# A change to a kernel

A Trainium2 kernel in raw Bass. Each change is traced through the code before it is run; then its result is given, and at the end why.

## The inputs

From the reference program:

~~~python
kernel_name = 'mk_adaln_d1_jaxref_r4_0fc955'
~~~

The reference program's inputs, by name, type and shape:

~~~text
L0_attn_x: float32 [2, 2048, 256]
L0_attn_ln_w: float32 [256]
L0_attn_ln_b: float32 [256]
L0_attn_f_W_in: float32 [1024, 256]
L0_attn_f_W_conv: float32 [512, 4]
L0_attn_f_b_conv: float32 [512]
L0_attn_f_W_x: float32 [48, 512]
L0_attn_f_W_dt: float32 [512, 16]
L0_attn_f_b_dt: float32 [512]
L0_attn_f_A_log: float32 [512, 16]
L0_attn_f_D: float32 [512]
L0_attn_f_W_out: float32 [256, 512]
L0_attn_b_W_in: float32 [1024, 256]
L0_attn_b_W_conv: float32 [512, 4]
L0_attn_b_b_conv: float32 [512]
L0_attn_b_W_x: float32 [48, 512]
L0_attn_b_W_dt: float32 [512, 16]
L0_attn_b_b_dt: float32 [512]
L0_attn_b_A_log: float32 [512, 16]
L0_attn_b_D: float32 [512]
L0_attn_b_W_out: float32 [256, 512]
L0_ffn_gate_w: float32 [8, 256]
L0_ffn_w1: float32 [8, 256, 256]
L0_ffn_b1: float32 [8, 256]
L0_ffn_w2: float32 [8, 256, 256]
L0_ffn_b2: float32 [8, 256]
L0_ffn_w3: float32 [8, 256, 256]
L0_ffn_b3: float32 [8, 256]
L0_ffn_sw1: float32 [512, 256]
L0_ffn_sw2: float32 [512, 256]
L0_ffn_sw3: float32 [256, 512]
L0_c: float32 [2, 256]
L0_wmod: float32 [256, 1536]
~~~

## The kernel

This version passes the check below. Parts that the changes do not touch are left out, as marked.

~~~python
from contextlib import ExitStack
import concourse.bass as bass
from concourse import mybir
ALU = mybir.AluOpType
ACT = mybir.ActivationFunctionType
AX_X = mybir.AxisListType.X
F32 = mybir.dt.float32
U32 = mybir.dt.uint32
I32 = mybir.dt.int32
P = 128
BATCH, SEQ, DM = 2, 2048, 256
DI = 2 * DM
DS = 16
DR = DM // 16
TAPS = 4
HALO = TAPS - 1
TB = 512
NBLK = BATCH * SEQ // TB
# ... lines 19 to 21 left out
NC = DI // P
GN = 4
NG = DS // GN
CH = P // GN
UNITS = NC * GN
STEPS = 2 * NBLK
ALL_UNITS = STEPS * UNITS
RING = 7
DBU = 3
# ... lines 31 to 39 left out
SPARE = NE * REGION
TOKENS = BATCH * SEQ
OUT_ROWS = TOKENS + 2 * NE * P
# ... lines 43 to 59 stand in the diff
def bank_uses():
    uses = [("turn", 0, 0), ("turn", 0, 1), ("x", 0, 0), ("x", 0, 1), ("conv", 0, 0), ("conv", 0, 1), ("x", 0, 2), ("x", 0, 3),
            ("conv", 0, 2), ("conv", 0, 3), ("xdbl", 0, 0)] + [("dt", 0, c) for c in range(NC)]
    uses += [("x", 1, 0), ("x", 1, 1), ("conv", 1, 0)]
    for q in range(STEPS):
# ... lines 65 to 70 left out
    uses += [("out", STEPS - 1, 0), ("out", STEPS - 1, 1)]
    return {use: n for n, use in enumerate(u for u in uses if 0 <= u[1] < STEPS)}
# ... lines 73 to 76 left out
def on_pool(U):
    return U % GN == GN - 1
# ... lines 79 to 86 left out
def mixer_and_experts(nc, A, out):
    with ExitStack() as top:
        sem = lambda name: top.enter_context(nc.semaphore(name))
        dram = lambda name, shape: nc.dram_tensor(name, shape, F32, kind="Internal").ap()
# ... lines 91 to 95 left out
        taps_dram = dram("taps_scratch", (2 * NC, P, TAPS * P))
# ... lines 97 to 99 left out
        psum = top.enter_context(nc.psum_tensor("psum", [P, 8, TB], F32))
        def pad_to(stack, address):
            if address > nc.sbuf_base:
                stack.enter_context(nc.sbuf_tensor(f"pad{address}", [P, (address - nc.sbuf_base) // 4], F32))
        keep = lambda name, shape, dt=F32: top.enter_context(nc.sbuf_tensor(name, shape, dt))
        ident = keep("ident", [P, P])
        mix = ExitStack()
        sb2 = lambda name, shape, dt=F32: mix.enter_context(nc.sbuf_tensor(name, shape, dt))
# ... lines 108 to 118 left out
        w_out = sb2("w_out", [P, 2, NC, DM])
        neg_a = sb2("neg_a", [P, 2, UNITS, NG])
# ... lines 121 to 129 left out
        sp_tmp = sb2("sp_tmp", [P, NC, TB])
        t_blk = sp_tmp[:, 0:2, :].rearrange("p a b -> p (a b)")
        x_dbl = sp_tmp[0:48, NC - 1, :]
        dt = sb2("dt", [P, NC, TB])
        dtu = dt
        with_decays = nc.sbuf_base
        dt_rep = sb2("dt_rep", [P, 2, GN, TB])
        dtu_rep = sb2("dtu_rep", [P, 1, TB])
        with_scans = nc.sbuf_base
        pre = ExitStack()
        sb1 = lambda name, shape, dt=F32: pre.enter_context(nc.sbuf_tensor(name, shape, dt))
        w_mod = sb1("w_mod", [P, 3, KD, 2 * DM])
        cT = sb1("cT", [P, KD, BATCH])
        c_wide = sb1("c_wide", [P, KD, BATCH, P])
        w_conv = sb1("w_conv", [P, 2, NC, TAPS])
        d_skip = sb1("d_skip", [P, 2, NC])
        mod_abs = sb1("mod_abs", [P, BATCH, DM])
# ... lines 147 to 152 stand in the diff
        minus_half = sb1("minus_half", [P, NT])
        minus_one = sb1("minus_one", [P, NT])
        minus_mean = sb1("minus_mean", [P, NBLK * NT])
        H = sb1("H", [P, NBLK * NT, DM])
        xn = sb1("xn", [P, 3, NT, DM])
        xnT_out = sb1("xnT_out", [P, 2, KD, TB])
        pre.close()
        dbu = sb2("dbu", [P, DBU, NG, TB])
        hst = sb2("hst", [P, RING, NG, TB])
        sz = sb2("sz", [P, NC, TB])
        b_rep[1] = sb2("b_rep1", [P, NG, TB])
        c_rep[1] = sb2("c_rep1", [P, NG, TB])
        mix.close()
        PS_A, PS_U, PS_Y, PS_P = 0, 4, 5, 6
# ... lines 167 to 170 left out
        before = sb3("before", [P, P])
# ... lines 172 to 251 left out
        w_loaded = sem("w_loaded")
        w_in_loaded = sem("w_in_loaded")
        w_late = sem("w_late")
        conv_loaded = sem("conv_loaded")
# ... lines 256 to 258 left out
        consts = sem("consts")
        same_set = sem("same_set")
        half_set = sem("half_set")
        taps_built = sem("taps_built")
        late_taps_built = sem("late_taps_built")
        taps_kept = [sem("taps_kept0"), sem("taps_kept1")]
        neg_a_done = sem("neg_a_done")
        diag_done = sem("diag_done")
        w_out_done = sem("w_out_done")
# ... lines 268 to 312 left out
        t_loaded = sem("t_loaded")
# ... lines 314 to 378 left out
        def take_bank(pe, kind, q, index):
            n = BANK_USE[kind, q, index]
# ... lines 381 to 383 left out
        def filled(eng, kind, q, index):
            n = BANK_USE[kind, q, index]
            eng.wait_ge(bank_full[n % 2], n // 2 + 1)
            return PS_P + n % 2, bank_free[n % 2]
        def drained(eng, kind, q, index):
# ... lines 389 to 395 stand in the diff
            else:
                eng.wait_ge(vector_mult_done, vector_mults(U))
        def dbu_free(eng, U):
            if U >= DBU:
                eng.wait_ge(scan_done, NG * (U - DBU + 1))
# ... lines 401 to 415 left out
        def _(sp):
# ... lines 417 to 421 left out
            for dst, name in ((w_conv, "w_conv"), (b_conv, "b_conv")):
                sp.dma_start(dst[:], A[name]).then_inc(conv_loaded, 16)
            for dst, name in ((ln_w, "ln_w"), (ln_b, "ln_b")):
                sp.dma_start(dst[:], A[name]).then_inc(ln_loaded, 16)
            sp.dma_start(w_in[:, 0], A["w_in"][:, 0]).then_inc(w_in_loaded, 16)
            load_x(1, SEG - 2, 2)
            for dst, name in ((w_x, "w_x"), (w_dt, "w_dt"), (b_dt, "b_dt"), (neg_a, "a_log"), (d_skip, "d_skip")):
                sp.dma_start(dst[:], A[name]).then_inc(w_loaded, 16)
            load_x(SEG, SEG, 3)
# ... lines 431 to 439 stand in the diff
            def block_of(q):
                i = q // 2
                return i if q % 2 == 0 else (i // SEG) * SEG + (SEG - 1 - i % SEG)
            def load_xnT(q):
                if q < 4:
                    for half in range(2):
                        sp.wait_ge(xnT_stored[half], 16 * NBLK // 2)
                filled(sp, "z", q - 2, 3)
# ... lines 448 to 473 left out
            def store_dt(q, c):
                sp.wait_ge(dt_done, NC * q + c + 1)
                if q >= 2:
                    sp.wait_ge(dt_loaded[c % 2], 16 * GN * ((NC * (q - 2) + c) // 2 + 1))
                sp.dma_start(dt_dram[q % 2, c].rearrange("j d t -> (j d) t"), dt[:, c, :]).then_inc(dt_stored, 16)
            def spread_dt(q, c):
                G = NC * q + c
                sp.wait_ge(dt_stored, 16 * (G + 1))
                if G >= 2:
                    sp.wait_ge(exp_done, NG * GN * (G - 1))
# ... lines 484 to 497 left out
            def load_sum(q):
# ... lines 499 to 502 left out
                sp.wait_ge(dt_done, NC * min(q + 1, STEPS - 1) + 2)
                sp.dma_start(t_blk, t_dram[block_of(q)]).then_inc(t_loaded, 16)
            def store_sum(q):
                for b in range(2):
                    drained(sp, "out", q, b)
# ... lines 508 to 522 stand in the diff
                if q + 1 < STEPS:
                    load_taps(q + 1, 2)
                    load_taps(q + 1, 3)
# ... lines 526 to 529 left out
                store_dt(q, 3)
# ... lines 531 to 533 left out
                if q + 2 < STEPS:
# ... lines 535 to 549 left out
            sp.wait_ge(xp_ready, 3 * NC * STEPS)
            sp.wait_ge(prod_done, UNITS * (STEPS - 1))
            sp.wait_ge(chunk_summed, NC * (STEPS - 1))
            sp.wait_ge(mod_stored, 16)
            for dst, name in ((gate, "gate"), (fmod, None)):
                sp.dma_start(dst[:], mod_dram if name is None else A[name]).then_inc(f_gate_loaded, 16)
# ... lines 556 to 564 left out
            for dst, name in ((sw1, "sw1"), (sw2, "sw2"), (sw3, "sw3")):
                sp.dma_start(dst[:], A[name]).then_inc(f_sw_loaded, 16)
# ... lines 567 to 575 left out
            sp.wait_ge(t_stored, 16 * STEPS)
            for dst, name in ((w13, "w13"), (b13, "b13"), (w2, "w2")):
                src = A[name].broadcast_to((P, A[name].shape[1])) if name == "b13" else A[name]
                sp.dma_start(dst[:].rearrange("p a b -> p (a b)"), src).then_inc(f_w_loaded, 16)
# ... lines 580 to 617 left out
        def _(pool):
            nc.gpsimd.memset(ident[:], 0.0).then_inc(consts, 1)
            nc.gpsimd.memset(same[:], 0.0).then_inc(same_set, 1)
            nc.gpsimd.memset(minus_half[:], -0.5).then_inc(half_set, 1)
            nc.gpsimd.memset(minus_one[:], -1.0).then_inc(half_set, 1)
            pool.wait_ge(consts, 1)
            nc.gpsimd.affine_select(out=ident[:], in_=ident[:], compare_op=ALU.not_equal, fill=1.0,
                                    base=0, pattern=[[-1, P]], channel_multiplier=1).then_inc(consts, 1)
            nc.gpsimd.memset(no_halo[:], 0.0).then_inc(zeroed, 1)
            for n, away in enumerate(range(-P + CH, P, CH)):
                pool.wait_ge(same_set, n + 1)
                nc.gpsimd.affine_select(out=same[:], in_=same[:], compare_op=ALU.not_equal, fill=1.0,
                                        base=away, pattern=[[-1, P]], channel_multiplier=1).then_inc(same_set, 1)
# ... lines 631 to 643 left out
            pool.wait_ge(consts, 2)
            pool.wait_ge(half_set, 2)
            pool.wait_ge(conv_loaded, 32)
# ... lines 647 to 655 left out
            def add_dt(q, c):
                part = LOG_PART if q > 0 else FIRST_LOG
                pool.wait_ge(sp_done, 2 * q + (1 if c < part[0].stop else 2))
                nc.gpsimd.tensor_tensor(dt[:, c, :], dt[:, c, :], sp_tmp[:, c, :], ALU.add).then_inc(dt_done, 1)
            def step_input(q, c):
                pool.wait_ge(dt_stored, 16 * (NC * q + c + 1))
                nc.gpsimd.tensor_tensor(dtu[:, c, :], dt[:, c, :], xc[:, q % 2, c, :], ALU.mult).then_inc(dtu_done, 1)
# ... lines 663 to 669 left out
            def weigh(U):
# ... lines 671 to 673 left out
                pool.wait_ge(scan_done, NG * (U + 1))
# ... lines 675 to 712 left out
                    nc.gpsimd.tensor_copy(carry[:], region_i[:]).then_inc(f_const, 1)
            def norm_power(p):
                pool.wait_ge(f_var, p + 1)
# ... lines 716 to 724 stand in the diff
                q, t = divmod(T, UNITS)
                ahead = q + 1 < STEPS
                if t % GN == 1:
                    multiply(T + 2)
                if ahead:
                    if t == 12:
                        add_dt(q + 1, 0)
                    if t == 13:
                        step_input(q + 1, 0)
                    if t == 14:
                        add_dt(q + 1, 1)
                if T > 0:
# ... lines 737 to 773 left out
            def tiles(s, r):
# ... lines 775 to 785 left out
                nc.gpsimd.indirect_dma_start(
                    out, bass.IndirectOffsetOnAxis(ap=target_u[:, r:r + 1], axis=0), yt[:, r % 4, :], None,
                    compute_op=ALU.add).then_inc(y_stored[r % 4], 16)
            tile_loop(pool, tiles)
        @block.scalar
        def _(act):
# ... lines 792 to 799 left out
            def copy_mod(b, j, parts):
                act.wait_ge(mod_full, mod_order(b, j) + 1)
                for n, add in enumerate(parts):
# ... lines 803 to 805 left out
                    if add:
                        nc.scalar.activation(out_, in_, ACT.Identity, bias=1.0).then_inc(mod_copied, 1)
                    else:
# ... lines 809 to 820 stand in the diff
            copy_mod(1, 2, (1, 0))
            def normalise(n):
                k = ORDER[n]
                act.wait_ge(h_done, NT * (n + 1))
                act.wait_ge(p1_shift, 2 * n + 2)
                if n >= 3:
                    act.wait_ge(xnT_full, KD * (n - 2))
                for tt in range(NT):
# ... lines 829 to 844 stand in the diff
                if n == 0:
                    bank, free = filled(act, "turn", 0, kd)
                else:
                    bank, free = turn_bank(n, kd), None
                if n >= 4 and kd == 0:
                    act.wait_ge(xnT_stored[n % 2], 16 * (n // 2))
                dst = xnT[:, n, kd, :] if n < 2 else xnT_out[:, n % 2, kd, :]
                nc.scalar.activation(dst, psum[:, bank, :], ACT.Identity, scale=ln_w[:, kd:kd + 1],
                                     bias=ln_b[:, kd:kd + 1]).then_inc(xnT_copied, 1)
                if n == 0:
                    act.wait_ge(xnT_copied, kd + 1)
                    act.sem_inc(free, 1)
            def keep_block(n):
                k = ORDER[n]
                act.wait_ge(h_done, NT * (n + 1))
                act.dma_start(t_dram[k], H[:, k * NT:(k + 1) * NT, :].rearrange("p t d -> p (t d)")
                              ).then_inc(h_stored, 16)
# ... lines 862 to 870 stand in the diff
                D = q % 2
                before, body, after = ((slice(0, HALO), slice(HALO, HALO + TB), slice(TB - HALO, TB)) if D == 0 else
                                       (slice(TB, TB + HALO), slice(0, TB), slice(0, HALO)))
                if k >= 2:
                    filled(act, "conv", *divmod(k - 2, NC))
                if q // 2 % SEG == 0:
                    nc.scalar.activation(xp[:, c % 2, before], no_halo[:], ACT.Copy).then_inc(xp_ready, 1)
                else:
                    act.wait_ge(xp_ready, 3 * (k - 2 * NC + 1))
                    nc.scalar.activation(xp[:, c % 2, before], halo[:, D, c, :], ACT.Copy).then_inc(xp_ready, 1)
                bank, free = filled(act, "x", q, c)
                nc.scalar.activation(xp[:, c % 2, body], psum[:, bank, :], ACT.Copy).then_inc(xp_ready, 1)
                act.wait_ge(xp_ready, 3 * k + 2)
                nc.scalar.activation(halo[:, D, c, :], xp[:, c % 2, body][:, after], ACT.Copy).then_inc(xp_ready, 1)
                act.sem_inc(free, 1)
            def copy_z(q, c):
                if c == 0 and q > 0:
                    filled(act, "out", q - 1, 1)
                if c == 0 and q == 0:
                    for half in range(2):
# ... lines 891 to 900 stand in the diff
                bank, free = filled(act, "conv", q, c)
                nc.scalar.activation(xc[:, q % 2, c, :], psum[:, bank, :], ACT.Identity,
                                     bias=b_conv[:, q % 2, c:c + 1]).then_inc(free, 1)
            def silu_xc(q):
# ... lines 905 to 910 stand in the diff
                nc.scalar.activation(x_dbl, psum[0:48, bank, :], ACT.Copy).then_inc(free, 1)
            def softplus(q, c):
                if q > 0:
                    act.wait_ge(u_full, vector_mults(UNITS * (q - 1) + GN * c + 2))
                    act.wait_ge(dtu_stored, 16 * (NC * (q - 1) + c + 1))
                if c == 0 and q >= 2:
                    act.wait_ge(t_stored, 16 * (q - 1))
                if c == NC - 1:
                    act.wait_ge(bc_stored, 16 * (q + 1))
                bank, free = filled(act, "dt", q, c)
                nc.scalar.activation(dt[:, c, :], psum[:, bank, :], ACT.Relu,
                                     bias=b_dt[:, q % 2, c:c + 1]).then_inc(sp_relu, 1)
                nc.scalar.activation(sp_tmp[:, c, :], psum[:, bank, :], ACT.Abs,
                                     bias=b_dt[:, q % 2, c:c + 1]).then_inc(free, 1)
                drained(act, "dt", q, c)
                nc.scalar.activation(sp_tmp[:, c, :], sp_tmp[:, c, :], ACT.Exp, scale=-1.0).then_inc(sp_exp, 1)
            def softplus_log(q, part):
                chunks = LOG_PART[part] if q > 0 else FIRST_LOG[part]
                act.wait_ge(sp_exp, NC * q + chunks.stop)
                nc.scalar.activation(sp_tmp[:, chunks, :], sp_tmp[:, chunks, :], ACT.Ln, bias=1.0
                                     ).then_inc(sp_done, 1)
            def save_state(U):
                q, u = divmod(U, UNITS)
                last = TB - 1 if q % 2 == 0 else 0
                act.wait_ge(scan_done, NG * (U + 1))
                nc.scalar.activation(state[:, q % 2, u, :, :], hst[:, U % RING, :, last:last + 1], ACT.Copy
                                     ).then_inc(state_saved, 1)
            def decay(U, i):
                q, u = divmod(U, UNITS)
                G, j = divmod(U, GN)
                K = NG * U + i
                if j == 0 and i == 0:
                    act.wait_ge(dt_loaded[G % 2], 16 * GN * (G // 2 + 1))
                if K >= 4:
                    act.wait_ge(scan_done, K - 3)
# ... lines 946 to 986 stand in the diff
                for n in range(NG):
# ... lines 988 to 995 stand in the diff
                        silu_z(q)
                    if ahead:
                        if (t, n) in CONV_AT:
                            copy_conv(q + 1, CONV_AT.index((t, n)))
                        if (t, n) == SILU_X_AT:
                            silu_xc(q + 1)
                        if (t, n) in XP_AT[2:]:
                            copy_xp(q + 1, XP_AT.index((t, n)))
                        if (t, n) == XDBL_AT:
                            copy_x_dbl(q + 1)
                        if (t, n) in DT_AT:
                            softplus(q + 1, DT_AT.index((t, n)))
# ... lines 1008 to 1011 left out
            act.wait_ge(scan_done, NG * ALL_UNITS)
            act.wait_ge(pool_mult_done, pool_mults(ALL_UNITS - 1))
            act.wait_ge(f_const, F_CONST)
            nc.scalar.activation(send[:].rearrange("p m t d -> p (m t d)"),
                                 no_halo[:, 0:1].broadcast_to((P, 4 * NT * ROW)), ACT.Copy).then_inc(trash_set, 1)
            act.wait_ge(trash_set, 1)
            nc.scalar.activation(trash[:, :, DM], trash_no[:], ACT.Copy).then_inc(trash_set, 1)
            def turned(n):
                if n >= 2:
                    act.wait_ge(s_u_full, NC * (n - 1))
                for kd in range(KD):
                    act.wait_ge(t_full[kd], n + 1)
                    nc.scalar.activation(h2T[:, n % 2, kd, :], psum[:, kd, :], ACT.Copy).then_inc(t_free[kd], 1)
            def exp_scores(p):
                n = TAKEN[p]
                act.wait_ge(f_shift, p + 1)
                nc.scalar.activation(score[:, rows_of(n), :], score[:, rows_of(n), :], ACT.Exp).then_inc(f_exp, 1)
# ... lines 1029 to 1033 left out
            def scale_tokens(p, k):
# ... lines 1035 to 1040 left out
                for tt in range(NT):
                    t = n * NT + tt
                    nc.scalar.activation(send[:, m % 4, tt, 0:DM], h2[:, t, :], ACT.Copy, scale=weight[:, k, t:t + 1]
                                         ).then_inc(scaled, 1)
                nc.scalar.activation(send[:, m % 4, :, DM], token_no[:, rows_of(n)], ACT.Copy).then_inc(scaled, 1)
# ... lines 1046 to 1053 stand in the diff
                exp_scores(n)
                if n > 0:
                    scale_tokens(n - 1, 1)
# ... lines 1057 to 1062 left out
            def copy_tile(s, r):
# ... lines 1064 to 1066 left out
                nc.scalar.activation(xtT[:, r % 2, :], psum[:, r % 2, 0:DM], ACT.Copy).then_inc(xtT_copied, 1)
# ... lines 1068 to 1078 left out
            def copy_hidden(s, r):
# ... lines 1080 to 1082 left out
                nc.scalar.activation(hsT[:, r % 2, :], psum[:, 4 + r % 2, 0:DM], ACT.Copy).then_inc(hsT_copied, 1)
# ... lines 1084 to 1099 left out
        def _(dve):
            def statistics(ln, n):
# ... lines 1102 to 1114 left out
                nc.vector.tensor_scalar(rstd[:, ln, part], mv[:, ln, part, 1], EPS, None, ALU.add).then_inc(p1_var, 1)
            def modulate(n):
# ... lines 1117 to 1124 left out
                for tt in range(NT):
                    tile = H[:, k * NT + tt, :]
                    dve.wait_ge(p1_scaled, NT * n + tt + 1)
                    nc.vector.scalar_tensor_tensor(tile, tile, rstd[:, 0, k * NT + tt:k * NT + tt + 1], mod[:, b, 0, :],
                                                   ALU.mult, ALU.add).then_inc(h_done, 1)
            def bound_gates():
                dve.wait_ge(mod_copied, 10)
                for n, j in enumerate((2, 5)):
# ... lines 1133 to 1139 left out
                    nc.vector.scalar_tensor_tensor(mod[:, :, j, :], mod_sign[:], -1.0, mod_abs[:], ALU.add, ALU.mult
# ... lines 1141 to 1145 left out
                statistics(1, n)
            bound_gates()
            def gate_y(q, c):
# ... lines 1149 to 1160 stand in the diff
                dbu_free(dve, U)
                nc.vector.tensor_tensor(dbu[:, U % DBU, :, :],
                                        psum[:, PS_U:PS_U + 1, :].broadcast_to((P, NG, TB)),
                                        b_rep[U // UNITS % 2][:], ALU.mult).then_inc(vector_mult_done, 1)
            def scan(U, i):
# ... lines 1166 to 1172 left out
                dve.wait_ge(exp_done, NG * U + i + 1)
                nc.vector.tensor_tensor_scan(
                    time_order(hst[:, U % RING, i, :], backward), time_order(psum[:, PS_A + i, :], backward),
                    time_order(dbu[:, U % DBU, i, :], backward), start, ALU.mult, ALU.add).then_inc(scan_done, 1)
            def row(n, j, count):
                return fmod[:, n // SEG, j:j + 1, :].broadcast_to((P, count, DM))
            def norm_statistics(p):
# ... lines 1180 to 1182 left out
                half = p % 2
                nc.vector.tensor_tensor(tin[:, half], tin[:, half], row(n, 0, NT), ALU.mult).then_inc(f_x1, 1)
                dve.wait_ge(f_x1, 2 * p + 1)
                nc.vector.tensor_tensor(block_x1, block_x1, tin[:, half], ALU.add).then_inc(f_x1, 1)
# ... lines 1187 to 1190 left out
                for tt in range(NT):
                    nc.vector.bn_aggr(fmv[:, half, tt, :], fstats[:, tt, :]).then_inc(f_aggr, 1)
                dve.wait_ge(f_aggr, NT * p + NT)
                nc.vector.tensor_scalar(fvar[:, half], fmv[:, half, :, 1], EPS, None, ALU.add).then_inc(f_var, 1)
            def norm_apply(p):
                n, half = TAKEN[p], p % 2
# ... lines 1197 to 1201 left out
                for tt in range(NT):
                    t = n * NT + tt
                    dve.wait_ge(f_norm, NT * p + tt + 1)
                    nc.vector.scalar_tensor_tensor(h2[:, t, :], h2[:, t, :], frstd[:, half, tt:tt + 1],
                                                   fmod[:, n // SEG, 1, :], ALU.mult, ALU.add).then_inc(f_h2, 1)
# ... lines 1207 to 1277 left out
            def add_shared(j):
                for b in range(2):
# ... lines 1280 to 1288 left out
                    nc.vector.tensor_tensor(half_x1, half_x1, o_tmp[:], ALU.add).then_inc(s_x1, 1)
            for D in range(2):
                dve.wait_ge(taps_kept[D], 16)
            multiply(0)
            for T in range(ALL_UNITS):
                q, t = divmod(T, UNITS)
                if T + 1 < ALL_UNITS and not on_pool(T + 1):
# ... lines 1296 to 1302 stand in the diff
                for i in range(NG):
                    scan(T, i)
# ... lines 1305 to 1314 stand in the diff
                            gate_y(q, 2)
                if t == 8:
                    gate_y(q, 0)
            dve.wait_ge(f_const, F_CONST)
            dve.wait_ge(scan_done, NG * ALL_UNITS)
            h = hst[:, (ALL_UNITS - 1) % RING, :, :]
            nc.vector.tensor_tensor(h, h, c_rep[(STEPS - 1) % 2][:], ALU.mult).then_inc(prod_done, 1)
            dve.wait_ge(f_gate_loaded, 32)
            norm_statistics(0)
            for half in range(2):
# ... lines 1325 to 1333 stand in the diff
            place_tokens(0)
            for p in range(1, NBLK):
                shift_logits(p)
# ... lines 1337 to 1381 left out
            nc.vector.scalar_tensor_tensor(follows_u[:, 1:TILES], changes[:, 1:TILES], 16.0, landed[:, 0:TILES - 1],
                                           ALU.mult, ALU.add).then_inc(a_tables, 1)
# ... lines 1384 to 1388 left out
            def bias_hidden(s, r):
# ... lines 1390 to 1393 left out
                nc.vector.tensor_tensor(hx[:, r % 4:r % 4 + 1, :], psum[:, 2 + r % 2:3 + r % 2, :],
                                        b13[:, bass.ds(e, 1), :], ALU.add).then_inc(hx_done, 1)
                nc.vector.tensor_copy(target_u[:, r:r + 1], xt[:, r % 4, DM:DM + 1]).then_inc(target_kept, 1)
            def gate_rows(s, r):
                dve.wait_ge(gate_begun, s + 1)
                nc.vector.scalar_tensor_tensor(row_gate[:, r % 2, :], fmod[:, 1, 3, :], xt[:, r % 4, DM + 2:DM + 3],
                                               row_gate[:, r % 2, :], ALU.mult, ALU.add).then_inc(gate_done, 1)
# ... lines 1401 to 1404 left out
            def bias_result(s, r):
# ... lines 1406 to 1409 left out
                nc.vector.tensor_tensor(yt[:, r % 4:r % 4 + 1, :], psum[:, 6 + r % 2:7 + r % 2, 0:DM],
                                        b2[:, bass.ds(e, 1), :], ALU.add).then_inc(y_biased, 1)
# ... lines 1412 to 1424 left out
        def _(pe):
# ... lines 1426 to 1432 left out
            pe.wait_ge(consts, 2)
            def turn_xn(n, kd):
                if kd == 0:
                    pe.wait_ge(p1_norm, NT * (n + 1))
                if n == 0:
                    bank = take_bank(pe, "turn", 0, kd)[0]
                else:
# ... lines 1440 to 1448 stand in the diff
                                              xn[:, n % 3, tt, kd * P:(kd + 1) * P], ident[:])
                ins.then_inc(xnT_full, 1)
                if n == 0:
                    pe.wait_ge(xnT_full, kd + 1)
                    pe.sem_inc(bank_full[kd], 1)
            def turn_block(n):
                for kd in range(KD):
                    turn_xn(n, kd)
            def project_x(q, c):
                if c == 0:
                    if q < 2:
# ... lines 1460 to 1462 left out
                        else:
                            pe.wait_ge(w_late, 32)
                    else:
                        pe.wait_ge(xnT_loaded[q % 2], 16 * (q // 2))
                bank, full = take_bank(pe, "x", q, c)
# ... lines 1468 to 1471 left out
            def project_z(q, c):
                bank, full = take_bank(pe, "z", q, c)
                for k in range(KD):
                    ins = nc.tensor.matmul(psum[:, bank, :], w_in[:, q % 2, k, DI + c * P:DI + (c + 1) * P],
                                           xnT[:, q % 2, k, :], start=(k == 0), stop=(k == KD - 1))
                ins.then_inc(full, 1)
            def convolve(q, c):
                k = NC * q + c
                pe.wait_ge(taps_loaded[c % 2], 16 * (k // 2 + 1))
                pe.wait_ge(xp_ready, 3 * k + 2)
                bank, full = take_bank(pe, "conv", q, c)
                for j in range(TAPS):
                    at = j if q % 2 == 0 else HALO - j
                    ins = nc.tensor.matmul(psum[:, bank, :], taps[:, c % 2, j, :], xp[:, c % 2, at:at + TB],
                                           start=(j == 0), stop=(j == TAPS - 1))
# ... lines 1487 to 1500 stand in the diff
                bank, full = take_bank(pe, "xdbl", q, 0)
                for c in range(NC):
                    ins = nc.tensor.matmul(psum[0:48, bank, :], w_x[:, q % 2, c, :], xc[:, q % 2, c, :],
                                           start=(c == 0), stop=(c == NC - 1))
                ins.then_inc(full, 1)
            def project_dt(q, c):
                if c == 0:
                    drained(pe, "xdbl", q, 0)
                bank, full = take_bank(pe, "dt", q, c)
                rows = slice(ROWS, ROWS + DR) if q % 2 == 0 else slice(0, DR)
                nc.tensor.matmul(psum[:, bank, :], w_dt[rows, c * P:(c + 1) * P], x_dbl[rows, :],
                                 start=True, stop=True).then_inc(full, 1)
            def spread_input(U):
                G, j = divmod(U, GN)
                c = G % NC
                if j == 0:
                    pe.wait_ge(dtu_done, G + 1)
                if U > 0:
                    pe.wait_ge(vector_mult_done, vector_mults(U) - 1)
                part = slice(CH * j, CH * (j + 1))
                nc.tensor.matmul(psum[:, PS_U, :], same[part, :], dtu[part, c, :], start=True, stop=True
                                 ).then_inc(u_full, 1)
            def sum_chunk(G):
# ... lines 1524 to 1529 stand in the diff
                    for j in range(GN):
                        ins = nc.tensor.matmul(psum[CH * j:CH * (j + 1), PS_Y, :], same[:, 0:CH],
                                               hst[:, (GN * G + j) % RING, i, :], start=False, stop=(i == NG - 1))
                ins.then_inc(chunk_summed, 1)
            turn_block(0)
            for c in range(2):
# ... lines 1536 to 1566 stand in the diff
                if ahead:
                    if t == 0:
# ... lines 1569 to 1576 stand in the diff
                        project_xdbl(q + 1)
                    if t == 10:
                        project_dt(q + 1, 0)
                        project_dt(q + 1, 1)
                    if t == 11:
                        project_dt(q + 1, 2)
                    if t == 13:
                        project_dt(q + 1, 3)
# ... lines 1585 to 1590 left out
                if q + 2 < STEPS:
                    if t == 14:
                        project_x(q + 2, 0)
                    if t == 15:
# ... lines 1595 to 1606 stand in the diff
                    project_z(q, 3)
                if t == 14 and q + 2 < STEPS:
                    project_x(q + 2, 1)
            def turn(p):
                n = TAKEN[p]
                pe.wait_ge(f_h2, NT * (p + 1))
                for kd in range(KD):
                    if p > 0:
                        pe.wait_ge(t_free[kd], p)
                    for tt in range(NT):
                        ins = nc.tensor.transpose(psum[:, kd, tt * P:(tt + 1) * P],
                                                  h2[:, n * NT + tt, kd * P:(kd + 1) * P], ident[:])
                    ins.then_inc(t_full[kd], 1)
            def router(n):
                for kd in range(KD):
                    pe.wait_ge(t_free[kd], n + 1)
# ... lines 1623 to 1640 left out
            def shared_hidden(c, j):
                for bank, w, free, full in ((S_G[c % 2], sw1, s_silu, s_g_full), (S_U[c % 2], sw2, s_u, s_u_full)):
                    if NC * j + c > 1:
                        pe.wait_ge(free, NC * j + c - 1)
# ... lines 1645 to 1670 left out
            for b in range(2):
                drained(pe, "out", STEPS - 1, b)
# ... lines 1673 to 1790 left out
~~~

## The check

Each version is built for the chip and then run in the instruction-level simulator with its race detector on. The run must end, and the outputs must be finite and agree with the reference within bounds. A version can fail by a data race, a semaphore race, a deadlock, NaN or inf, wrong values, a read of memory that it has not written, or a refusal by the build. The simulator fills memory that was never written with NaN and refuses most reads of bytes that still belong to an earlier tile.

## Change 1, to the kernel above

~~~diff
--- before.py
+++ after.py
@@ -43,17 +43,20 @@
 ORDER = [0, 3, 1, 2, 4, 7, 5, 6]
 X_LOADS = [0, 1, 2, 2, 3, 3, 3, 3]
 LAST = NBLK - 1
+LATE = 5
 ROUTE = 8
 S_G, S_U, S_O = (3, 5), (4, 6), (7, 4)
 F_CONST = 15
 TAKEN = [n for n in range(NBLK) if n not in (SEG, NBLK - 1)] + [NBLK - 1, SEG]
 XP_AT = [(15, 0), (15, 2), (3, 0), (3, 2)]
 CONV_AT = [(2, 1), (2, 2), (5, 1), (6, 0)]
+OUT_AT = [(4, 1), (5, 0)]
 SILU_X_AT = (6, 3)
 Z_AT = [(7, 1), (7, 3), (8, 1), (8, 3)]
 SILU_Z_AT = (8, 3)
 XDBL_AT = (9, 1)
 DT_AT = [(11, 0), (11, 1), (11, 3), (13, 2)]
+EXP_AND_LN = "natural_log_exp_and_others"
 LOG_AT = [(11, 3), (13, 3)]
 LOG_PART = [slice(0, NC - 1), slice(NC - 1, NC)]
 FIRST_LOG = [slice(0, 1), slice(1, NC)]
@@ -147,6 +150,7 @@
         mod_sign = sb1("mod_sign", [P, BATCH, DM])
         taps_out = sb1("taps_out", [P, 2 * NC, TAPS, P])
         mod = sb1("mod", [P, BATCH, 6, DM])
+        pad_to(pre, with_scans + (DBU + 3) * NG * TB * 4)
         stats = sb1("stats", [P, NT, 6])
         mv = sb1("mv", [P, 2, NBLK * NT, 2])
         rstd = sb1("rstd", [P, 2, NBLK * NT])
@@ -389,7 +393,7 @@
             n = BANK_USE[kind, q, index]
             eng.wait_ge(bank_free[n % 2], n // 2 + 1)
         def turn_bank(n, kd):
-            return PS_Y if n == LAST else 2 * ((n - 1) % 2) + kd
+            return PS_Y if n >= LATE else 2 * ((n - 1) % 2) + kd
         def mult_ready(eng, U):
             if on_pool(U):
                 eng.wait_ge(pool_mult_done, pool_mults(U))
@@ -431,9 +435,6 @@
             sp.wait_ge(taps_built, NC)
             sp.dma_start(taps_dram[0:NC].rearrange("k p n -> p k n"),
                          taps_out[:, 0:NC].rearrange("p k t m -> p k (t m)")).then_inc(taps_kept[0], 16)
-            sp.wait_ge(late_taps_built, NC * TAPS)
-            sp.dma_start(taps_dram[NC:2 * NC].rearrange("k p n -> p k n"),
-                         taps_out[:, NC:2 * NC].rearrange("p k t m -> p k (t m)")).then_inc(taps_kept[1], 16)
             sp.dma_start(w_in[:, 1], A["w_in"][:, 1]).then_inc(w_late, 16)
             sp.dma_start(w_out[:], A["w_out"]).then_inc(w_late, 16)
             sp.wait_ge(taps_kept[0], 16)
@@ -508,15 +509,18 @@
                 sp.dma_start(t_dram[block_of(q)], t_blk).then_inc(t_stored, 16)
             for k in range(6):
                 if k == NC:
+                    sp.wait_ge(late_taps_built, NC * TAPS)
+                    sp.dma_start(taps_dram[NC:2 * NC].rearrange("k p n -> p k n"),
+                                 taps_out[:, NC:2 * NC].rearrange("p k t m -> p k (t m)")).then_inc(taps_kept[1], 16)
                     sp.wait_ge(taps_kept[1], 16)
                 load_taps(*divmod(k, NC))
             spread_rows(0)
             store_dt(0, 0)
             spread_dt(0, 0)
             spread_dtu(0, 0)
-            store_dt(0, 1)
             sp.wait_ge(mod_step, 8)
             sp.dma_start(mod_dram, mod[:, :, 2:6, :]).then_inc(mod_stored, 16)
+            store_dt(0, 1)
             for q in range(STEPS):
                 spread_dt(q, 1)
                 store_dt(q, 2)
@@ -716,9 +720,9 @@
                 nc.gpsimd.tensor_tensor(frstd[:, p % 2], fvar[:, p % 2], minus_half3[:], ALU.pow).then_inc(f_rstd, 1)
             power(LAST, 0)
             add_dt(0, 0)
-            step_input(0, 0)
             power(LAST, 1)
             shift(LAST)
+            step_input(0, 0)
             add_dt(0, 1)
             step_input(0, 1)
             for T in range(ALL_UNITS):
@@ -809,12 +813,6 @@
                         nc.scalar.activation(out_, in_, ACT.Copy).then_inc(mod_copied, 1)
             for b in range(BATCH):
                 copy_mod(b, 0, (0, 1))
-            act.wait_ge(consts, 2)
-            act.wait_ge(conv_loaded, 32)
-            for c in range(NC):
-                for tap in range(TAPS):
-                    nc.scalar.activation(taps_out[:, NC + c, tap, :], ident[:], ACT.Copy,
-                                         scale=w_conv[:, 1, c, tap:tap + 1]).then_inc(late_taps_built, 1)
             copy_mod(0, 1, (None,))
             copy_mod(0, 2, (1, 0))
             copy_mod(1, 1, (None,))
@@ -829,16 +827,24 @@
                     tile = k * NT + tt
                     nc.scalar.activation(xn[:, n % 3, tt, :], H[:, tile, :], ACT.Identity, scale=rstd[:, 1, tile:tile + 1],
                                          bias=minus_mean[:, tile:tile + 1]).then_inc(p1_norm, 1)
+            def late_taps():
+                act.wait_ge(consts, 2)
+                act.wait_ge(conv_loaded, 32)
+                for c in range(NC):
+                    for tap in range(TAPS):
+                        nc.scalar.activation(taps_out[:, NC + c, tap, :], ident[:], ACT.Copy,
+                                             scale=w_conv[:, 1, c, tap:tap + 1]).then_inc(late_taps_built, 1)
             def skip_weights():
                 for D in range(2):
                     for c in range(NC):
                         nc.scalar.activation(diag_d[:, D, c, :], ident[:], ACT.Copy, scale=d_skip[:, D, c:c + 1]
                                              ).then_inc(diag_done, 1)
+            def negate_decays():
+                act.wait_ge(w_loaded, 16 * 5)
+                nc.scalar.activation(neg_a[:], neg_a[:], ACT.Exp).then_inc(neg_a_done, 1)
+                act.wait_ge(neg_a_done, 1)
+                nc.scalar.activation(neg_a[:], neg_a[:], ACT.Copy, scale=-1.0).then_inc(neg_a_done, 1)
             normalise(0)
-            act.wait_ge(w_loaded, 16 * 5)
-            nc.scalar.activation(neg_a[:], neg_a[:], ACT.Exp).then_inc(neg_a_done, 1)
-            act.wait_ge(neg_a_done, 1)
-            nc.scalar.activation(neg_a[:], neg_a[:], ACT.Copy, scale=-1.0).then_inc(neg_a_done, 1)
             act.wait_ge(ln_loaded, 32)
             def copy_turned(n, kd):
                 act.wait_ge(xnT_full, KD * n + kd + 1)
@@ -862,9 +868,11 @@
                 act.wait_ge(xnT_copied, KD * (n + 1))
                 src = xnT[:, n] if n < 2 else xnT_out[:, n % 2]
                 act.dma_start(xnT_dram[k], src.rearrange("p k t -> p (k t)")).then_inc(xnT_stored[n % 2], 16)
-            def copy_block(n):
+            def turn_copies(n):
                 for kd in range(KD):
                     copy_turned(n, kd)
+            def copy_block(n):
+                turn_copies(n)
                 keep_block(n)
             def copy_xp(q, c):
                 k = NC * q + c
@@ -891,10 +899,14 @@
                         act.wait_ge(xnT_stored[half], 16 * NBLK // 2)
                 bank, free = filled(act, "z", q, c)
                 nc.scalar.activation(sz[:, c, :], psum[:, bank, :], ACT.Copy).then_inc(free, 1)
+            def copy_out(q, b):
+                bank, free = filled(act, "out", q, b)
+                nc.scalar.activation(t_blk[:, b * TB:(b + 1) * TB], psum[:, bank, :], ACT.Copy).then_inc(free, 1)
             def silu_z(q):
                 for c in (NC - 2, NC - 1):
                     drained(act, "z", q, c)
                 nc.scalar.activation(sz[:], sz[:], ACT.Silu).then_inc(sz_done, 1)
+                nc.scalar.preload_act_table_set(EXP_AND_LN)
             def copy_conv(q, c):
                 if c == 0 and q >= 2:
                     act.wait_ge(chunk_summed, NC * (q - 1))
@@ -905,6 +917,7 @@
                 for c in (NC - 2, NC - 1):
                     drained(act, "conv", q, c)
                 nc.scalar.activation(xc[:, q % 2], xc[:, q % 2], ACT.Silu).then_inc(xc_done, 1)
+                nc.scalar.preload_act_table_set(EXP_AND_LN)
             def copy_x_dbl(q):
                 act.wait_ge(dt_done, NC * q)
                 bank, free = filled(act, "xdbl", q, 0)
@@ -946,41 +959,54 @@
                 nc.scalar.activation(psum[:, PS_A + i, :], dt_rep[:, G % 2, j, :], ACT.Exp,
                                      scale=neg_a[:, q % 2, u, i:i + 1]).then_inc(exp_done, 1)
             act.wait_ge(zeroed, 1)
-            copy_block(0)
+            turn_copies(0)
             for c in range(2):
                 copy_xp(0, c)
+            keep_block(0)
+            late_taps()
+            copy_conv(0, 0)
             normalise(1)
-            copy_conv(0, 0)
-            normalise(2)
             copy_conv(0, 1)
-            copy_block(1)
             for c in range(2, NC):
                 copy_xp(0, c)
-            copy_block(2)
+            normalise(2)
             copy_conv(0, 2)
             normalise(3)
             copy_conv(0, 3)
             silu_xc(0)
-            copy_block(3)
+            copy_block(1)
+            normalise(4)
             copy_x_dbl(0)
             softplus(0, 0)
             softplus_log(0, 0)
-            normalise(4)
-            for c in range(1, NC):
-                softplus(0, c)
-            softplus_log(0, 1)
-            skip_weights()
-            copy_block(4)
+            for n in range(2, LATE):
+                copy_block(n)
             normalise(5)
-            for c in range(2):
-                copy_xp(1, c)
-            copy_block(5)
-            normalise(6)
-            act.wait_ge(w_late, 32)
-            nc.scalar.activation(w_out[:], w_out[:], ACT.Copy, scale=0.5).then_inc(w_out_done, 1)
-            copy_block(6)
-            normalise(LAST)
+            negate_decays()
             act.wait_ge(neg_a_done, 2)
+            def first_units(T, n):
+                if (T, n) == (0, 3):
+                    softplus(0, 1)
+                    softplus(0, 2)
+                if (T, n) == (1, 0):
+                    softplus(0, 3)
+                    softplus_log(0, 1)
+                if (T, n) == (1, 1):
+                    copy_xp(1, 0)
+                    copy_xp(1, 1)
+                if (T, n) == (1, 2):
+                    copy_block(5)
+                    normalise(6)
+                if (T, n) == (1, 3):
+                    copy_block(6)
+                    normalise(LAST)
+                if (T, n) == (2, 0):
+                    copy_block(LAST)
+                if (T, n) == (3, 1):
+                    skip_weights()
+                if (T, n) == (4, 1):
+                    act.wait_ge(w_late, 32)
+                    nc.scalar.activation(w_out[:], w_out[:], ACT.Copy, scale=0.5).then_inc(w_out_done, 1)
             for T in range(ALL_UNITS):
                 q, t = divmod(T, UNITS)
                 ahead = q + 1 < STEPS
@@ -988,8 +1014,9 @@
                     if n == 3 and T > 0 and keeps_state(T - 1):
                         save_state(T - 1)
                     decay(T, n)
-                    if T == 0 and n == 3:
-                        copy_block(LAST)
+                    first_units(T, n)
+                    if q > 0 and (t, n) in OUT_AT:
+                        copy_out(q - 1, OUT_AT.index((t, n)))
                     if (t, n) in Z_AT:
                         copy_z(q, Z_AT.index((t, n)))
                     if (t, n) == SILU_Z_AT:
@@ -1046,8 +1073,11 @@
                 nc.scalar.activation(send[:, m % 4, :, DM + 1:ROW],
                                      batch_flag[:, n // SEG:n // SEG + 1, :].broadcast_to((P, NT, BATCH)), ACT.Copy
                                      ).then_inc(scaled, 1)
+            copy_out(STEPS - 1, 0)
             for n in range(NBLK):
                 turned(n)
+                if n == 0:
+                    copy_out(STEPS - 1, 1)
                 if n > 0:
                     scale_tokens(n - 1, 0)
                     silu_shared(0, n - 1)
@@ -1149,12 +1179,6 @@
                 dve.wait_ge(chunk_summed, NC * q + c + 1)
                 dve.wait_ge(sz_done, q + 1)
                 nc.vector.tensor_tensor(sz[:, c, :], psum[:, PS_Y, :], sz[:, c, :], ALU.mult).then_inc(yg_done, 1)
-            def add_out(q, b):
-                if b == 0:
-                    dve.wait_ge(t_loaded, 16 * (q + 1))
-                bank, free = filled(dve, "out", q, b)
-                dst = t_blk[:, b * TB:(b + 1) * TB]
-                nc.vector.tensor_tensor(dst, dst, psum[:, bank, :], ALU.add).then_inc(free, 1)
             def multiply(U):
                 dve.wait_ge(u_full, vector_mults(U))
                 b_ready(dve, U)
@@ -1296,7 +1320,7 @@
                     multiply(T + 1)
                 if T == 1:
                     dve.wait_ge(mod_stored, 16)
-                if T == 2:
+                if T == 3:
                     dve.wait_ge(h_stored, 16 * NBLK)
                     for half in range(2):
                         dve.wait_ge(xnT_stored[half], 16 * NBLK // 2)
@@ -1305,10 +1329,6 @@
                     if i == 1:
                         if t == 2 and q > 0:
                             gate_y(q - 1, 3)
-                        if t == 3 and q > 0:
-                            add_out(q - 1, 0)
-                        if t == 4 and q > 0:
-                            add_out(q - 1, 1)
                         if t == 10:
                             gate_y(q, 1)
                         if t == 14:
@@ -1325,9 +1345,7 @@
                 nc.vector.memset(mask[:, half, NT, :], 0.0).then_inc(mask_clear, 1)
             gate_y(STEPS - 1, NC - 1)
             norm_apply(0)
-            add_out(STEPS - 1, 0)
             norm_statistics(1)
-            add_out(STEPS - 1, 1)
             shift_logits(0)
             norm_apply(1)
             rank_experts(0)
@@ -1440,9 +1458,9 @@
                     bank = turn_bank(n, kd)
                     if n == 1:
                         pe.wait_ge(mod_copied, 10)
-                    elif n == LAST:
+                    elif n > LATE or (n == LATE and kd > 0):
                         pe.wait_ge(xnT_copied, KD * n + kd)
-                    else:
+                    elif n < LATE:
                         pe.wait_ge(xnT_copied, KD * (n - 1))
                 for tt in range(NT):
                     ins = nc.tensor.transpose(psum[:, bank, tt * P:(tt + 1) * P],
@@ -1487,14 +1505,18 @@
                 ins.then_inc(full, 1)
             def project_out(q, b):
                 if b == 0:
+                    if q == 0:
+                        pe.wait_ge(w_out_done, 1)
+                    pe.wait_ge(t_loaded, 16 * (q + 1))
                     pe.wait_ge(yg_done, NC * (q + 1))
                 bank, full = take_bank(pe, "out", q, b)
+                nc.tensor.matmul(psum[:, bank, :], ident[:], t_blk[:, b * TB:(b + 1) * TB], start=True, stop=False)
                 for half in range(2):
                     tok = slice((2 * b + half) * P, (2 * b + half + 1) * P)
                     for c in range(NC):
                         ins = nc.tensor.matmul(psum[:, bank, half * DM:(half + 1) * DM],
                                                sz[:, c, tok], w_out[:, q % 2, c, :],
-                                               start=(c == 0), stop=(c == NC - 1))
+                                               start=False, stop=(half == 1 and c == NC - 1))
                 ins.then_inc(full, 1)
             def project_xdbl(q):
                 pe.wait_ge(xc_done, q + 1)
@@ -1524,6 +1546,8 @@
                 q, c = divmod(G, NC)
                 if G > 0:
                     pe.wait_ge(yg_done, G)
+                else:
+                    pe.wait_ge(diag_done, 2 * NC)
                 nc.tensor.matmul(psum[:, PS_Y, :], diag_d[:, q % 2, c, :], xc[:, q % 2, c, :], start=True, stop=False)
                 pe.wait_ge(prod_done, GN * (G + 1))
                 for i in range(NG):
@@ -1536,31 +1560,29 @@
                 project_x(0, c)
             for c in range(2):
                 convolve(0, c)
-            turn_block(1)
             for c in range(2, NC):
                 project_x(0, c)
-            turn_block(2)
             for c in range(2, NC):
                 convolve(0, c)
-            turn_block(3)
+            turn_block(1)
             pe.wait_ge(w_loaded, 16 * 5)
             project_xdbl(0)
-            for c in range(NC):
+            for c in range(2):
                 project_dt(0, c)
-            turn_block(4)
+            for n in range(2, LATE):
+                turn_block(n)
+            pe.wait_ge(same_set, 8)
+            spread_input(0)
+            project_dt(0, 2)
+            spread_input(1)
+            spread_input(2)
+            project_dt(0, 3)
             for c in range(2):
                 project_x(1, c)
-            turn_block(5)
-            turn_block(6)
-            pe.wait_ge(same_set, 8)
-            spread_input(0)
             convolve(1, 0)
-            turn_xn(LAST, 0)
-            spread_input(1)
-            turn_xn(LAST, 1)
+            for n in range(LATE, NBLK):
+                turn_block(n)
             pe.wait_ge(xnT_copied, KD * NBLK)
-            pe.wait_ge(diag_done, 2 * NC)
-            pe.wait_ge(w_out_done, 1)
             for T in range(ALL_UNITS):
                 q, t = divmod(T, UNITS)
                 ahead = q + 1 < STEPS
@@ -1569,8 +1591,6 @@
                         convolve(q + 1, 1)
                     if t == 2:
                         project_x(q + 1, 2)
-                    if t == 4:
-                        convolve(q + 1, 2)
                     if t == 5:
                         convolve(q + 1, 3)
                     if t == 8:
@@ -1595,12 +1615,14 @@
                         convolve(q + 2, 0)
                 if t % GN == 1 and T > GN:
                     sum_chunk(T // GN - 1)
-                if T + 2 < ALL_UNITS and not on_pool(T + 2):
+                if 0 < T < ALL_UNITS - 2 and not on_pool(T + 2):
                     spread_input(T + 2)
                 if t == 2 and ahead:
                     project_x(q + 1, 3)
                 if t == 3 and q > 0:
                     project_out(q - 1, 1)
+                if t == 4 and ahead:
+                    convolve(q + 1, 2)
                 if t == 6:
                     project_z(q, 1)
                 if t == 7:
~~~

### Trace

1. Hunks in order.
- Constants: LATE, OUT_AT, EXP_AND_LN.
- `pad_to(pre, ...)` goes before `stats`.
- `turn_bank`: blocks 5 to 7 go to PS_Y (bank 4).
- SP: the late taps store moves to k == NC. The mod store moves before `store_dt(0, 1)`.
- Pool: `step_input(0, 0)` goes after `shift(LAST)`.
- ACT: late taps and decay negation become functions. The prologue is reordered, `first_units` moves work inside the unit loop, `copy_out` is new, and two table preloads are added.
- DVE: `add_out` is gone and the H/xnT wait moves from T == 2 to T == 3.
- PE: turn waits change, `project_out` adds t_blk through `ident`, the `diag_done` and `w_out_done` waits move, the prologue is reordered, and conv 2 comes later within t == 4.

2. Bank order. PE issues turn 0,1; x 2,3; conv 4,5; x 6,7; conv 8,9; xdbl 10; dt 11..14; x(1,·) 15,16; conv(1,0) 17. This matches the printed head of `bank_uses`. Use 13 needs 11 freed (`softplus(0, 0)`). Use 14 needs 12 (ACT (0,3)), 15 needs 13 (same place), 16 needs 14 (ACT (1,0)), and 17 needs 15 (`copy_xp(1, 0)` at (1,1)). Every release comes from work that does not need the later use.

3. Is there a deadlock at the start of the loop? `decay(0, n)` needs only dt_loaded. `decay(1, 0)` has K = 4 and waits scan_done 1. `scan(0, 0)` follows `multiply(1)`, which needs u_full 2 from `spread_input(1)`, which waits for `multiply(0)`. PE has only `project_dt(0, 2)` before that, and it needs `softplus(0, 0)`. `spread_input(2)` waits for `multiply(1)`, issued at DVE T = 0. `softplus_log(0, 1)` at (1,0) lets Pool do `add_dt(0, 1)`. On SP the mod store now comes first and waits on mod_step 8, which DVE gives before its loop, so DVE's T == 1 wait on mod_stored ends. PE's `xnT_copied` 16 comes from `copy_block(LAST)` at (2,0), where `decay(2, 0)` needs scan_done 5. That is met, since u_full 3 was given in the prologue. No cycle appears.

4. Turn banks. Block 3 reuses banks 0,1 after xnT_copied 4, and block 4 reuses 2,3 after 6. Block 5, kd 0 takes bank 4 with no wait, and nothing has used bank 4 before it. Block 5, kd 1 waits 11; block 6 waits 12 and 13. `sum_chunk(0)` follows xnT_copied 16. Banks 0..3 are read out by ACT before ACT writes them in decay. These close.

5. Late taps. SP waits `late_taps_built` 16 at k == 4. ACT builds them before `copy_conv(0, 0)`, needing only consts and conv_loaded. DVE waits `taps_kept[D]` before `multiply(0)`. Closed.

6. `project_out`. The identity matmul covers all 512 columns with start=True, and the 256-column matmuls add with start=False. On one bank that is the single `first_mm` the Trainium skill's PSUM page asks for. Operands are fp32 SBUF, with `t_blk[:, b*512:...]` holding two 256-wide token tiles, matching `half * DM`. t_blk is guarded by t_loaded 16(q+1). ACT overwrites half b only after bank_full, and `store_sum` waits on `drained`. The printed ACT order is x3 (3,2), out0 (4,1), out1 (5,0), conv2 (5,1), consistent with PE; the loop part of `bank_uses` and the site of `project_out(q-1, 0)` are left out.

7. Overlay of `pre` on `dbu`/`hst`, offsets from with_scans in bytes, alignment padding left out. w_mod is 3·2·512·4 = 12288, so 0..12288. cT reaches 12304, c_wide 14352, w_conv 14480, d_skip 14512, mod_abs 16560, mod_sign 18608, taps_out 34992, mod 47280. The pad goes to 6·8192 = 49152. stats to xnT_out add 54272, ending at 103424. The later set is 24576 + 57344 + 3·8192 = 106496, so it is still the larger and space is unaffected. hst slot 3 starts at 49152, so stats and H are first hit by `scan(3, ·)`, after the T == 3 wait. mod lies in hst slots 1 and 2, and DVE waits mod_stored at T == 1 before `scan(1, ·)`. Those moved waits hold.

8. Which `pre` tensors does the moved ACT work still read? `normalise(6)`, `normalise(LAST)`: rstd, minus_mean, H, all above 49152 and read before (2,0); `copy_block(5)` to `copy_block(LAST)`: H and xnT_out, above 49152 too. The w_out scaling touches only w_out. `skip_weights` at (3,1) reads `scale=d_skip[:, D, c:c + 1]`, which lies at 14480..14512 before alignment padding. Small alignment padding would not move it out.

9. Who writes slot 1? `multiply(1)`, since 1 % DBU = 1 and unit 1 is not on Pool, runs at DVE T = 0 and writes the whole [NG, TB] slot. ACT reaches `skip_weights` after `decay(3, 1)`, K = 13, waiting scan_done 10. So `multiply(1)` is already complete, and d_skip holds products of u and B. The old code built diag_d before the loop, and PE waited on diag_done there. Now diag_d will be built from garbage on every schedule and feed `sum_chunk`.

10. Is the read also unordered with a write? The next slot-1 write is `multiply(4)` (4 % 3 = 1), issued by DVE at T = 3 ahead of `scan(3, 0)`. Its waits are u_full from `spread_input(4)` (PE T = 2, after dtu_done 2 and `multiply(2)`), b_ready, and `dbu_free`: scan_done ≥ 8. DVE has passed `scan(2, 3)`, which needs exp_done 12, that is `decay(2, 3)`. None of these waits on diag_done or anything ACT does after `decay(3, 1)`. In the other direction, ACT holds only scan_done 10, before `multiply(4)`. The eight reads of d_skip are issued before `decay(3, 2)`. DVE's write and ACT's reads of `d_skip`'s bytes have no edge either way. The `diag_done` wait sits on PE at `sum_chunk(0)`, T = 5, too late to hold DVE at T = 3.

11. Remaining places. `preload_act_table_set(EXP_AND_LN)` names a set the Trainium skill's ScalarE page lists; the skill does not say more about the call. `negate_decays` runs before the first decay with its wait of 2. w_out scaling at (4,1) precedes PE's first out at T = 19, guarded by w_out_done.

12. Weighing. One placement is at fault: skip_weights inside the loop reads d_skip under dbu slot 1. It gives an unordered pair with `multiply(4)`, which the race detector should report during the run, and certain wrong skip values, seen only at the final comparison. The race is expected first; wrong values are the second possibility.

Verdict before the run: it fails with a data race (chance of passing: 5 in 100).

### Result

The version read memory that it had not written, or went out of bounds.

~~~text
RuntimeError: Attempt to read data for sbuf tensor d_skip (id: 35) accessed memory that's potentially conflicting with
  - dbu (line 110, 
~~~

## Trying a fix

Steps 8 and 9 found this fault: the message's `d_skip` read is the one in `skip_weights` at (3, 1), and `dbu` is the later tensor over the same bytes. The message is cut after `dbu (line 110,`. While `d_skip` lies under `dbu` slot 1, the reads must be ordered before `multiply(1)`.

~~~diff
--- before.py
+++ after.py
@@ -980,4 +980,5 @@
             softplus(0, 0)
             softplus_log(0, 0)
+            skip_weights()
             for n in range(2, LATE):
                 copy_block(n)
@@ -1003,6 +1004,4 @@
                 if (T, n) == (2, 0):
                     copy_block(LAST)
-                if (T, n) == (3, 1):
-                    skip_weights()
                 if (T, n) == (4, 1):
                     act.wait_ge(w_late, 32)
~~~

The reads now precede `copy_block(2)`, whose `xnT_copied` 6 PE awaits in `turn_block(4)` before `spread_input(0)`; DVE's multiplies follow through `u_full`. `copy_x_dbl(0)` already orders ACT after PE's `w_loaded` wait, so `d_skip` has landed. The moved function has no wait, so it adds no deadlock, and counts and space stay the same. The remaining risk is a second fault in the other moved work, such as bank order or a left-out wait. Chance of passing: 77 in 100.

The patched version passed the check.

The run confirms that `d_skip` is no longer read after `dbu` has taken its bytes; it was not run on a chip. The patch cures the fault with one existing chain and adds no wait. It gives up one part of the change: the eight `diag_d` activations return to the ACT prologue instead of running at (3, 1). The other moved work stays where the change put it, and no run tested any of those hunks alone.

## Why change 1 failed

The deciding rule is the check's: most reads of bytes another tensor has taken, this one among them, are refused, even where semaphores fix the order of the write and the read.

In the passing kernel, `skip_weights()` preceded `copy_block(4)` on ACT. `turn_block(6)` waited for `xnT_copied` 10, and `spread_input(0)` came after it, so no `multiply` could run earlier.

A chip would be harmed: `diag_d` would be built from products in place of the skip weights.

The trace in hindsight. Step 12 went wrong. Step 9 had the overwrite, but step 12 said the bad values would be "seen only at the final comparison" and put the race first. It never tested the check's own sentence, that the simulator "refuses most reads of bytes that still belong to an earlier tile", against `d_skip` under `dbu`. Step 9 shows `multiply(1)` ordered before the read by `scan_done` 10, so that pair is an ordered overwrite, not a race, and the refusal comes at the first such read.

The pair in step 10, `multiply(4)` against the reads, does lack an edge in the printed waits, but it is only a later hazard; in the patched version the reads precede `multiply(0)`, so it is closed too.

Step 11 also took T = 19 as the first output projection. That is the printed site of `project_out(q - 1, 1)`; the b = 0 call, which carries the `w_out_done` wait, is at a site not printed. The conclusion there was closed too firmly, though the patched version passed with that placement kept.

Steps 1 and 4 also named the wrong bank. `PS_A, PS_U, PS_Y, PS_P = 0, 4, 5, 6` makes `PS_Y` bank 5. Bank 4 is `PS_U`, which `spread_input(0)` to `spread_input(2)` write before `turn_block(5)`, so "nothing has used bank 4 before it" is false. In the printed lines nothing writes `PS_Y` before block 5, so the slip did not affect the outcome.

To carry over. When a change moves a read of an overlaid tensor later, compute its byte range against the overlay's slots and find the last write before the read. If that write belongs to the newer tensor and is ordered first, that pair is no race, but the value is lost, and this simulator refuses most such reads.
